# A change to a kernel

A Trainium2 kernel in Tile. Each change is traced through the code before it is run; then its result is given, and at the end why.

## The inputs

The reference program's inputs, by name, type and shape:

~~~text
L0_attn_x: float32 [1, 2048, 512]
L0_attn_w_qkv: float32 [1536, 512]
L0_attn_b_qkv: float32 [1536]
L0_attn_w_out: float32 [512, 512]
L0_attn_b_out: float32 [512]
L0_ffn_gate_W_packed: int32 [4096, 256]
L0_ffn_gate_scales: float32 [4096, 16]
L0_ffn_up_W_packed: int32 [4096, 256]
L0_ffn_up_scales: float32 [4096, 16]
L0_ffn_down_W_packed: int32 [512, 2048]
L0_ffn_down_scales: float32 [512, 128]
~~~

## The kernel

This version passes the check below. Parts that the changes do not touch are left out, as marked.

~~~python
import itertools
import math
from contextlib import ExitStack
import concourse.bass as bass
import concourse.tile as tile
from concourse import mybir
from concourse.masks import make_identity
from concourse._compat import with_exitstack
F32 = mybir.dt.float32
F16 = mybir.dt.float16
BF16 = mybir.dt.bfloat16
U32 = mybir.dt.uint32
I32 = mybir.dt.int32
AF = mybir.ActivationFunctionType
ALU = mybir.AluOpType
AX = mybir.AxisListType
P = 128
S = 2048
D = 512
H = 16
HD = 32
NT = S // P
NB = S // 512
NG = 8
NPAIR = H // 2
# ... lines 26 to 31 stand in the diff
    nc = tc.nc
    PSUM = bass.MemoryType.PSUM
    const = ctx.enter_context(tc.tile_pool(name="const", bufs=1))
    res = ctx.enter_context(tc.tile_pool(name="res", bufs=1))
    small = ctx.enter_context(tc.tile_pool(name="small", bufs=2))
    store = ctx.enter_context(tc.tile_pool(name="store", bufs=1, space=bass.MemoryType.DRAM))
    ps_one = ctx.enter_context(tc.tile_pool(name="ps_one", bufs=7, space=PSUM))
    ps_acc = ctx.enter_context(tc.tile_pool(name="ps_acc", bufs=1, space=PSUM))
    wts = ctx.enter_context(tc.tile_pool(name="wts", bufs=2))
    def weights(nm):
        return wts.tile([P, 7 * 512], F32, tag="w", name=nm)
    xquad = [res.tile([P, 4, D], F32, tag=f"xq{t}", name=f"xq{t}") for t in range(NT // 4)]
    xpair = [xquad[t // 2][:, 2 * (t % 2) : 2 * (t % 2) + 2, :] for t in range(NT // 2)]
    xs = [xpair[t // 2][:, t % 2, :] for t in range(NT)]
    def load_x(tb):
        for t in range(4 * tb, 4 * tb + 4):
# ... lines 48 to 57 left out
    class Norm:
        def __init__(
            self, phase, tb, t_out, temp, on_act=(0, 1, 2, 3), on_pool=(), moments_on_act=False, power=False
        ):
            nm = f"{phase}_{tb}"
            tiles = [xs[4 * tb + i] for i in range(4)]
# ... lines 64 to 66 left out
            if moments_on_act:
                total, square = column("total"), column("square")
                def sums():
                    for i in range(4):
                        nc.scalar.activation(temp(f"sum_{nm}_{i}"), tiles[i], AF.Identity, accum_out=total[:, i : i + 1])
                    nc.scalar.activation(total, total, AF.Identity, scale=-1.0 / D)
                def squares():
                    for i in range(4):
                        nc.scalar.activation(
                            temp(f"sq_{nm}_{i}"), tiles[i], AF.Square, bias=total[:, i : i + 1],
# ... lines 77 to 86 left out
            def scales():
                if power:
                    if moments_on_act:
                        nc.gpsimd.tensor_scalar(rstd, square, 1.0 / D, EPS, ALU.mult, ALU.add)
# ... lines 91 to 93 left out
                    if moments_on_act:
# ... lines 95 to 98 left out
                else:
                    nc.scalar.activation(rstd, mv[:, :, 1], AF.Sqrt, bias=eps)
# ... lines 101 to 104 left out
            xn = [None] * 4
            def normalize(i):
                xn[i] = temp(f"xn_{nm}_{i}")
                if i in on_act:
                    nc.scalar.activation(xn[i], tiles[i], AF.Identity, bias=nbias[:, i : i + 1], scale=rstd[:, i : i + 1])
                else:
                    eng = nc.gpsimd if i in on_pool else nc.vector
                    eng.tensor_scalar(xn[i], tiles[i], mv[:, i, 0:1], rstd[:, i : i + 1], ALU.subtract, ALU.mult)
            def transpose(i):
                xnv = xn[i].rearrange("t (jc p b) -> t jc b p", jc=2, b=2)
                pt = ps_one.tile([P, 4, P], F32, tag="one", name=f"pt_{nm}_{i}")
                for k in range(4):
                    nc.tensor.transpose(pt[:, k, :], xnv[:, k // 2, k % 2, :], ident)
                nc.scalar.copy(t_out[:, :, i * P : (i + 1) * P], pt)
# ... lines 119 to 123 left out
        def steps(self):
            first, second = self.moments
            def rest():
                second()
                self.scales()
            return [first, rest] + self.tiles()
# ... lines 130 to 132 left out
    def x_transposed(phase, tb):
        return res.tile([P, 4, 512], F32, tag=f"xT{tb}", name=f"xT_{phase}_{tb}")
    kept, kept_sums = {}, {}
    def ffn(phase, finish, behind, loads, ready=(), first_w=None):
        with tc.tile_pool(name=f"w{phase}", bufs=1) as wp, tc.tile_pool(name=f"dq{phase}", bufs=1) as dq, tc.tile_pool(
            name=f"act{phase}", bufs=1
        ) as ap:
            def load_codes(m, g, h):
                nm = f"{phase}_{m}_{g}_{h}"
                pk = dq.tile([P, 512], I32, tag="pk", name=f"pk_{nm}", bufs=2)
                sc = dq.tile([P, 512], F32, tag="sc", name=f"sc_{nm}", bufs=2)
                if m < 2:
                    cols = slice(256 * h, 256 * h + 256)
                    nc.sync.dma_start(out=pk.rearrange("p (c n) -> p c n", c=2), in_=packed[m][g][:, :, cols])
                    for c in range(2):
                        nc.sync.dma_start(
                            out=sc[:, bass.ts(c, 256)],
# ... lines 150 to 179 left out
            class Rows:
# ... lines 181 to 189 left out
                def steps(self, m):
                    w = self.w[:, m]
                    a11, a21, a12, a22, s3, s2, s4 = [w[:, i] for i in range(7)]
                    eng = nc.gpsimd
                    return dequant_steps(
                        m, self.g, self.h, *self.codes[m],
                        lambda b: w[:, :4, b, :],
                    ) + [
                        lambda: eng.tensor_tensor(s3, a11, a21, ALU.subtract),
                        lambda: eng.tensor_tensor(s2, a22, s3, ALU.subtract),
                        lambda: eng.tensor_tensor(a21, a21, a22, ALU.add),
                        lambda: eng.tensor_tensor(s4, a12, s2, ALU.subtract),
                    ]
                def keep(self):
                    keep((self.g, self.h), self.flat)
                def inner_sums(self):
                    key = self.g, self.h
                    kept_sums[key] = store.tile([P, 4, 7, P], F32, tag=f"kept_sums_{key}", name=f"kept_sums_{key}")
                    steps = []
# ... lines 209 to 227 left out
            xT, xsum = {}, {}
            def token_sums(tp):
                eng = nc.vector
# ... lines 231 to 234 left out
                t3, t2, t4 = [t[:, i] for i in range(3)]
# ... lines 236 to 241 left out
            def token_factors(tp):
                b1, b2, t = xT[2 * tp], xT[2 * tp + 1], xsum[tp]
                b11, b21, t1, b22 = b1[:, 0:2, :], b1[:, 2:4, :], b2[:, 0:2, :], b2[:, 2:4, :]
                t3, t2, t4 = [t[:, i] for i in range(3)]
# ... lines 246 to 255 left out
            def slot(g, rows, tp, sums, fill, rate, groups=()):
# ... lines 257 to 271 left out
                for m, done in ((0, gelu), (1, gated)):
# ... lines 273 to 277 left out
                    for i in ORDER:
                        ps = ps_one.tile([P, 512], F32, tag="one", name=f"{names[m]}{i}_{nm}")
# ... lines 280 to 313 left out
            def down_pieces(g, tp, wd, inter):
# ... lines 315 to 317 left out
                eng, parts = (nc.gpsimd, 2) if phase == 1 else (nc.vector, 1)
# ... lines 319 to 329 left out
                b11, t1, b21, b22, t3, t2, t4 = [wd[:, i] for i in range(7)]
                b = [None, b11, b21, b22, t4, t1, t2, t3]
                u = {}
                def piece(i, q):
                    nm = f"{phase}_{g}_{tp}_{q}"
                    ps = ps_one.tile([P, 2, 256], F32, tag="one", name=f"po{i}_{nm}")
                    for j in range(2):
                        for k in range(2):
                            nc.tensor.matmul(
                                ps[:, j, :], lhsT=a[i][:, k, bass.ts(2 * q + j, P)], rhs=b[i][:, k, :],
                                start=(k == 0), stop=(k == 1),
                            )
                    x1, x2 = xpair[4 * tp + q], xpair[4 * tp + 2 + q]
                    x11, x12, x21, x22 = [x_[:, :, h : h + 256] for x_ in (x1, x2) for h in (0, 256)]
                    def from_bank(dst, other):
                        stt(dst, ps, 0.5, other, ALU.mult, ALU.add)
                    adder = nc.vector if (g, tp, q) == (NG - 1, 1, 1) else nc.gpsimd
                    def add(dst, other):
                        adder.tensor_tensor(dst, dst, other, ALU.add)
                    def done(second, half, x_):
                        if g == NG - 1:
                            finish(8 * tp + 2 * q + 4 * second, half, x_)
                    def copied(key, bufs):
                        u[key, q] = ap.tile([P, 2, 256], F32, tag=f"d{key}", name=f"d{key}_{nm}", bufs=bufs)
                        nc.scalar.mul(u[key, q], ps, 0.5)
                    if i == 1:
                        copied(2, 2)
                    elif i == 2:
                        from_bank(x11, x11)
                        add(x11, u[2, q])
                        done(0, 0, x11)
                    elif i == 4:
                        from_bank(x21, x21)
                    elif i == 6:
                        from_bank(u[2, q], u[2, q])
                    elif i == 5:
                        copied(4, 1)
                        from_bank(x22, x22)
                        add(u[4, q], u[2, q])
                    elif i == 7:
                        from_bank(u[2, q], u[2, q])
                        add(x21, u[2, q])
                        done(1, 0, x21)
                        add(x22, u[2, q])
                        done(1, 1, x22)
                    else:
                        from_bank(u[4, q], u[4, q])
                        add(x12, u[4, q])
                        done(0, 1, x12)
                order = [(i, q) for q in range(2) for i in (1, 2, 4)] + [(i, q) for q in range(2) for i in (6, 5, 7, 3)]
                return sums, [lambda i=i, q=q: piece(i, q) for i, q in order]
            def down_steps(wd, g):
                steps = []
                for c in range(2):
                    steps += dequant_steps(2, g, c, *load_codes(2, g, c), lambda b, c=c: wd[:, 2 * c : 2 * c + 2, b, :])
                b11, b12, b21, b22, t3, t2, t4 = [wd[:, i] for i in range(7)]
                eng = nc.gpsimd
# ... lines 387 to 395 left out
            def normed(nm):
                return ap.tile([P, D], F32, tag="xn", name=nm, bufs=2)
# ... lines 398 to 401 left out
            if phase == 1:
# ... lines 403 to 409 left out
                n1 = Norm(
                    "f1", 1, xT[1], lambda nm: ap.tile([P, D], F32, tag=tags.pop(), name=nm, bufs=2),
# ... lines 412 to 431 left out
            fill = ([], [])
            for g in range(NG):
# ... lines 434 to 457 left out
                fill = down_pieces(g, 0, wd, [first[0], last[0]])
# ... lines 459 to 471 left out
                fill = down_pieces(g, 1, wd, [first[1], last[1]])
# ... lines 473 to 487 left out
    NP = len(problems) // 2
# ... lines 489 to 515 left out
    def second_ffn(finish, ready, slots):
        with tc.tile_pool(name="w2", bufs=1) as wp, tc.tile_pool(name="act2", bufs=1) as ap:
# ... lines 518 to 530 left out
            class Tokens:
# ... lines 532 to 537 left out
                def sums(self, x):
                    t3, t2, t4 = [self.ys[:, x, k, :] for k in range(3)]
# ... lines 540 to 543 left out
                def inner(self, t, eng=nc.vector):
# ... lines 545 to 549 left out
                    t3, t2, t4 = [self.ys[:, 2 * t : 2 * t + n, k, :] for k in range(3)]
# ... lines 551 to 561 left out
                def factors(self, i):
                    x = (None, 0, 1, 3, 6, 2, 5, 4)[i]
                    v = self.operand(x)
                    t1, t2, t3, t4 = self.sums(x)
                    return [None, v[:, 0, :256], v[:, 1, :256], v[:, 1, 256:], t4, t1, t2, t3]
            outs = {}
            def pair(n, tokens, pieces, hooks):
# ... lines 569 to 572 left out
                def bank(k):
                    return ps_one.tile([P, 2, 256], F32, tag="one", name=f"{k}_{nm}")
# ... lines 575 to 590 left out
                step = 0
# ... lines 592 to 627 left out
            def recombine(n):
                sums, gelus, gated = [], [], []
                half = n // NP
                for g, h, i in pair_of(n):
# ... lines 632 to 634 left out
                    def done(row, second, t, g=g, h=h):
                        gelus.append(lambda: nc.scalar.activation(t[:, 0, :], t[:, 0, :], AF.Gelu_apprx_tanh))
                        def gate():
                            key = half, g, h, second
                            if key not in inter:
                                inter[key] = ap.tile(
                                    [P, 2, 512], F32, tag=f"i{h}{second}", name=f"inter_f2_{half}_{g}_{h}_{second}",
                                    bufs=1 if h == second == 1 else 2,
# ... lines 643 to 670 left out
            def down(half, g):
# ... lines 672 to 684 left out
                def piece(i, q):
# ... lines 686 to 692 left out
                    ps = banks[key]
# ... lines 694 to 737 left out
            class Later:
# ... lines 739 to 749 left out
                def scales(self):
                    eng = nc.gpsimd
# ... lines 752 to 760 left out
                def transpose(self, i):
                    xnv = self.x[i].rearrange("t (jc p b) -> t jc b p", jc=2, b=2)
                    pt = ps_one.tile([P, 4, P], F32, tag="one", name=f"pt_later_{i}")
                    for k in range(4):
                        nc.tensor.transpose(pt[:, k, :], xnv[:, k // 2, k % 2, :], ident)
                    nc.scalar.copy(self.tiles[i // 4][:, :, (i % 4) * P : (i % 4 + 1) * P], pt)
# ... lines 767 to 770 left out
            def at(half, n, step, *steps):
                hooks.setdefault((half * NP + n, step), []).extend(steps)
# ... lines 773 to 796 left out
            t3, t2, t4, _ = outer_sums(*ready, nc.vector)
# ... lines 798 to 801 left out
            at(1, 0, 1, t2)
# ... lines 803 to 813 left out
            pieces = []
            for n in range(2 * NP + 1):
                mine = {k: hooks.pop((n, k), []) for k in range(7)}
                sums, gelus, gated = recombine(n - 1) if n else ([], [], [])
                for k, steps in zip((2, 5, 6) if n == NP else (1, 4, 6), (sums, gelus, gated)):
                    mine[k] = steps + mine[k]
                if n == 2 * NP:
                    pieces.pop(0)()
                    for f in sums + gelus:
                        f()
                    for piece in (pieces.pop(0), pieces.pop(1)):
                        piece()
                    for f in gated + down_sums[:2]:
                        f()
                    for piece in (pieces.pop(0), pieces.pop(0)):
                        piece()
                    for f in down_sums[2:]:
                        f()
                    for piece in pieces:
                        piece()
                    break
                if n + 4 < 2 * NP:
                    mine[6].append(call(fetch, slot(n + 4), pair_of(n + 4)))
                due = n % 7
                plan = [[], []]
                if pieces:
                    for k, f in enumerate(down_sums):
                        if due == (1, 1, 2, 3)[k]:
                            mine[(2, 5, 2, 2)[k]].append(f)
                    take = {NP - 1: 2, NP: 3, 2 * NP - 1: 1}.get(n, (1, 1, 2, 2, 2, 2, 4)[due])
                    mid = (take + 1) // 2
                    plan = [pieces[:mid], pieces[mid:take]]
                    del pieces[:take]
                pair(n, tokens, plan if any(plan) else None, mine)
                if n == NP + 6:
                    for q in range(2):
                        residual[q] = res.tile([P, 4, D], F32, tag=f"xq{q}", name=f"xq_second_{q}")
                        nc.sync.dma_start(out=residual[q].rearrange("p t n -> p (t n)"), in_=away[:, q, :])
                if due == 6:
                    assert len(pieces) == {NP - 1: 2, 2 * NP - 1: 3}.get(n, 0)
                    down_sums, new = down(n // NP, n % NP // 7)
                    pieces += new
    def attention(xT, xT_f, wqk_wv, next_w):
        with tc.tile_pool(name="aw", bufs=1) as aw, tc.tile_pool(name="qk", bufs=1) as qkp, tc.tile_pool(
            name="pp", bufs=4
        ) as pp, tc.tile_pool(name="an", bufs=2) as an:
            wqk_sb, wv_sb, bv_sb = qkv_views(wqk_wv)
            wo_bo = weights("wo_bo")
            wo_sb = wo_bo[:, : 4 * D].rearrange("p (u n) -> p u n", u=4)
            bo_sb = wo_bo[:, 4 * D : 5 * D]
            mrow = wo_bo[:, 5 * D :].bitcast(BF16)
# ... lines 865 to 869 left out
            nc.gpsimd.memset(mask_f, 0.0)
            nc.gpsimd.affine_select(
                out=mask_f[:, 3 * P :], in_=mask_f[:, 3 * P :], compare_op=ALU.is_ge, fill=MASKED, base=0,
                pattern=[[-1, P]], channel_multiplier=1,
            )
            mask_k = aw.tile([P, P], F32, tag="mask_k", name="mask_k")
            nc.gpsimd.memset(mask_k, 0.0)
            nc.gpsimd.affine_select(
                out=mask_k, in_=mask_k, compare_op=ALU.is_ge, fill=MASKED, base=0, pattern=[[1, P]], channel_multiplier=-1
            )
            bqk_sb = aw.tile([P, 2, NQ], F32, tag="bqk", name="bqk_sb")
            nc.sync.dma_start(out=bqk_sb, in_=bqk)
            nc.sync.dma_start(out=wo_sb, in_=wo)
# ... lines 883 to 932 stand in the diff
                    nc.tensor.matmul(
                        po, lhsT=attnT[u][:, bass.ts(t, P)], rhs=wo_sb[:, u, :], start=True, stop=True
                    )
                    nc.vector.tensor_tensor(xs[t], po, xs[t], ALU.add)
                return [lambda t=t: piece(t) for t in range(NT)]
            def quadrant(p, a):
                r = 2 * (p % 2) + a
                return slice(HD * r, HD * r + HD)
            later, divisions = [], {}
            def at(steps, piece):
                divisions.setdefault(now + steps, []).append(piece)
            pending, avs = [], [None]
            def run_later(now):
                while later and later[0][0] <= now:
                    later.pop(0)[1]()
            def around(g, whole, diagonal):
                n = len(whole) if g + 1 < NB else len(whole) // 2
                return whole[:n] + diagonal + whole[n:]
            def maxima(p):
                q, k = qT[(p // 2) % 2], kT[(p // 2) % 2]
                for g in range(NB):
                    parts = an.tile([P, 2, 4, g + 1], F32, tag=f"parts{g}", name=f"parts_{p}_{g}")
                    whole = [(i, kb) for i in range(4) for kb in range(g)]
                    steps = around(g, whole, [(i, g) for i in (3, 2, 1, 0)])
                    for i, kb in steps:
                        n = 512 if kb < g else (i + 1) * P
                        ps = [None, None]
                        def matmuls(a):
                            r = quadrant(p, a)
                            ps[a] = ps_one.tile([P, 512], F32, tag="one", name=f"pm_{p}_{g}_{i}_{kb}_{a}")
                            nc.tensor.matmul(
                                ps[a][:, :n], lhsT=q[r, bass.ts(4 * g + i, P)], rhs=k[r, kb * 512 : kb * 512 + n],
                                start=True, stop=True,
                            )
                        def rest(a, now):
                            most, scores = parts[:, a, i, kb : kb + 1], ps[a][:, :n]
                            if kb == g:
                                nc.vector.tensor_tensor_reduce(
                                    scores, scores, mask_f[:, 512 - n :], 1.0, MASKED, ALU.add, ALU.max, accum_out=most
                                )
                            else:
                                nc.vector.tensor_reduce(most, scores, AX.X, ALU.max)
                            if a == 1 and (i, kb) == steps[-1]:
                                finish(now)
# ... lines 977 to 983 stand in the diff
                                nc.gpsimd.tensor_copy(piece, left)
                                if j < 2:
                                    nxt = an.tile([P, 2, 4], F32, tag=f"left{j}", name=f"left{j}_{p}_{g}")
# ... lines 987 to 998 stand in the diff
            attnT = {}
            def attend(p, width):
                if p % 2 == 0:
                    attnT[p // 2] = an.tile([P, S], F32, tag="attnT", name=f"attnT_{p // 2}", bufs=3)
                dst = attnT[p // 2]
                def order(g):
                    return around(g, list(range(4 * g)), list(range(4 * g, 4 * g + 4)))
                def columns(product, operand, off, **kw):
                    for a in range(2):
                        for h in range(2):
                            group = slice(HD * (2 * a + h), HD * (2 * a + h) + HD)
                            if off <= h * P:
                                dst_ = avs[0][group, product, :].rearrange("p (x n) -> p x n", x=2)
                                rhs = operand[:, a, :].rearrange("p (x y n) -> p x y n", x=2, y=2)[:, :, h, :]
                            elif off <= (2 + h) * P:
# ... lines 1014 to 1017 left out
                            lhsT = ones_f if product else kw["v"][:, HD * a : HD * a + HD]
# ... lines 1019 to 1021 left out
                two, summing, summed = [], [], []
                def denominators():
                    for operand, off in summed.pop(0):
                        columns(1, operand, off)
                def values(g, n, off, pt):
                    c = order(g)[n]
                    if n == 0:
                        avs[0] = ps_acc.tile([P, 2, 256], F32, tag="acc", name=f"av_{p}_{g}")
                    columns(0, pt, off, v=vals[:, c, p % 4, :], start=(n == 0))
                    last = n + 1 == len(order(g))
                    if (n > 0 and n % 2 == 0) or last:
                        denominators()
                    if last:
# ... lines 1035 to 1041 stand in the diff
                            for r in range(4):
                                nc.sync.dma_start(out=flat[r : r + 1, :], in_=both[HD * r : HD * r + 1, 1, :])
                            nc.sync.dma_start(out=packs, in_=flat.rearrange("a (j n) -> (a j) n", j=4))
                        def inverse():
                            nc.vector.reciprocal(packs, packs)
                            back = store.tile([4, 256], F32, tag=f"back{g % 2}", name=f"back_{p}_{g}")
                            nc.sync.dma_start(out=back.rearrange("a (j n) -> (a j) n", j=4), in_=packs)
                            for r in range(4):
                                nc.sync.dma_start(out=rc[HD * r : HD * r + HD, :], in_=back[r].partition_broadcast(HD))
                        def chunk(j):
                            n = slice(j // 2 * P, j // 2 * P + P)
                            if j % 2 == 0:
                                nc.vector.reciprocal(rc[:, n], both[:, 1, n])
                            for a in range(2):
                                r = slice(HD * (2 * a + j % 2), HD * (2 * a + j % 2) + HD)
                                nc.gpsimd.tensor_tensor(
                                    dst[quadrant(p, a), bass.ts(4 * g + j, P)], both[r, 0, n], rc[r, n], ALU.mult
                                )
                        def divided(a, h):
                            r = slice(HD * (2 * a + h), HD * (2 * a + h) + HD)
                            to = dst[quadrant(p, a), bass.ts(g, 512)].rearrange("p (x y n) -> p x y n", x=2, y=2)[:, :, h, :]
                            x_, y_ = [v.rearrange("p (x n) -> p x n", x=2) for v in (both[r, 0, :], rc[r, :])]
                            nc.gpsimd.tensor_tensor(to, x_, y_, ALU.mult)
                        if direct:
                            for j in range(4):
                                at(2 + j, lambda j=j: chunk(j))
                        else:
                            at(4, inverse)
                            when = ((9, 10, 11, 12), (12, 13, 14, 15), (9, 10, 11, 12), (10, 10, 11, 11))[g]
                            for k in range(4):
                                at(when[k], lambda k=k: divided(k // 2, k % 2))
                def step(g, n, copied):
                    c = order(g)[n]
# ... lines 1075 to 1090 stand in the diff
                        r = rows_of(a)
                        nc.tensor.matmul(
                            ps[a][:, off:],
                            lhsT=k[r, bass.ts(c, P)],
                            rhs=q[r, g * 512 + off : (g + 1) * 512],
                            start=False, stop=True,
                        )
                    def rest():
                        pt = pp.tile([P, 2, 512], F32, tag="pt", name=f"pt_{p}_{g}_{c}")
# ... lines 1100 to 1115 stand in the diff
                        if plain[1] > off:
                            nc.scalar.activation(own, own, AF.Exp, scale=scale)
                        two.append((pt, off))
                        pending.append(lambda args=(g, n, off, pt): values(*args))
                    def tail():
                        while summing:
                            summing.pop(0)()
                        if n % 2 == 1:
                            (one, off_1), (other, off_2) = two
                            two.clear()
                            if n + 1 == len(order(g)) or off_1 == 2 * P:
# ... lines 1127 to 1133 stand in the diff
                                    for a, eng in enumerate(engines):
                                        eng.tensor_tensor(s[:, a, off_2:], one[:, a, off_2:], other[:, a, off_2:], ALU.add)
                                summed.append([(s, off_1)])
                                if off_2:
                                    summing.append(add)
                                else:
                                    add()
                        if len(pending) > 2:
                            pending.pop(0)()
                    return maxrows, matmuls, rest, tail, c >= 4 * g
                for g in range(NB):
                    for n in range(0, len(order(g)), width):
                        yield [step(g, n + i, i > 0) for i in range(width)]
            now = 0
            def spread(*lists):
                out = [[] for _ in range(NB)]
                for pieces in lists:
                    n = len(pieces) // NB
                    for g in range(NB):
                        out[g] += pieces[n * g : n * g + n]
                return out
            def block_of(n):
                return max(g for g in range(NB) if STARTS[g] <= n)
            def after_step(diagonal, fill):
                nonlocal now
                now += 1
                run_later(now)
                for step in divisions.pop(now, ()):
                    step()
                if diagonal:
# ... lines 1164 to 1200 stand in the diff
                if p == 5:
# ... lines 1202 to 1208 stand in the diff
                    o2, o3 = project_out(2), project_out(3)
                    fills = [o2[:4], o2[4:8], o2[8:12] + o3[:4], []]
                    for i in range(4):
                        extra.setdefault(STARTS[3] + i, []).append(o3[4 + i])
                    for tb in range(2):
                        xT_f.append(x_transposed("f2", tb))
                        norm = Norm(
                            "f2", tb, xT_f[tb], lambda nm: an.tile([P, D], F32, tag="xn", name=nm), (), power=True
                        )
# ... lines 1218 to 1229 stand in the diff
                    for a in range(2):
                        for maxrows, *_ in steps:
                            maxrows(a)
                        if other:
                            other[0](a)
                    for a in range(2):
                        for _, matmuls, *_ in steps:
                            matmuls(a)
                    if other:
                        other[1](0, now)
                    for _, _, rest, _, _ in steps:
                        rest()
                    if other:
                        other[1](1, now)
                    for _, _, _, tail, _ in steps:
                        tail()
                    for *_, diagonal in steps:
                        after_step(diagonal, fill)
                        for step in extra.get(n, ()):
                            step()
                        n += 1
            assert not later
            xT_f += [x_transposed("f2_sums", tb) for tb in (2, 3)]
            t3, t2, _, _ = outer_sums(*xT_f, nc.vector)
            for step in (t3, t2, outer_sums(*xT_f, nc.gpsimd)[3]):
                step()
            while pending:
                pending.pop(0)()
            for when in sorted(divisions):
                for step in divisions[when]:
                    step()
            for step in inner_first(xT_f[0], xT_f[3]):
                step()
            for piece in o2[12:] + o3[8:12]:
                piece()
            for piece in o3[12:]:
                piece()
    xT_a, xT_f, early = [], [], {}
    def norms_behind(temp):
        for tb in range(2):
            xT_a.append(x_transposed("a", tb))
        a, b = [Norm("a", tb, xT_a[tb], temp) for tb in range(2)]
        tiles = staggered(a, b)
        tiles[1].append(b.moments[1])
        tiles[2].append(b.scales)
# ... lines 1275 to 1278 left out
    def qkv_views(t):
        wqk_sb = t[:, : 2 * D].rearrange("p (j k n) -> p j k n", j=2, k=4)
        return wqk_sb, t[:, 2 * D : 6 * D].rearrange("p (k n) -> p k n", k=4), t[:, 6 * D :]
    def load_qkv():
        early["qkv"] = t = weights("wqk_wv")
        wqk_sb, wv_sb, bv_sb = qkv_views(t)
        nc.sync.dma_start(out=wqk_sb, in_=wqk[0])
        nc.sync.dma_start(out=wv_sb, in_=wv)
        nc.sync.dma_start(out=bv_sb, in_=bv.partition_broadcast(P))
# ... lines 1288 to 1293 left out
    def store_out(t, half, x_):
        rows = out[t * P : (t + 2) * P, half * 256 : half * 256 + 256]
# ... lines 1296 to 1309 left out
):
# ... lines 1311 to 1320 left out
    layout = {
        "x": np.asarray(L0_attn_x).reshape(S, D),
# ... lines 1323 to 1326 left out
        "down_codes": np.asarray(L0_ffn_down_W_packed).T.reshape(NG, 2, P, D).transpose(0, 2, 1, 3),
        "down_scales": np.asarray(L0_ffn_down_scales).T.reshape(NG, 2, 8, D),
        "wqk": wqkv[: 2 * D].reshape(2, NQ, P, 2, P, 2).transpose(1, 4, 0, 3, 5, 2).reshape(NQ, P, 2, 4, P),
        "bqk": bqkv[: 2 * D].reshape(2, NQ, P).transpose(2, 0, 1),
        "wv": wqkv[2 * D :].reshape(D, 2, P, 2).transpose(2, 1, 3, 0).reshape(P, 4, D),
        "bv": bqkv[2 * D :],
        "wo": np.asarray(L0_attn_w_out).T.reshape(4, P, D).transpose(1, 0, 2),
# ... lines 1334 to 1341 left out
    out = nc.dram_tensor("out_0", (S, D), F32, kind="ExternalOutput").ap()
# ... lines 1343 to 1351 left out
~~~

## The check

Each version is built for the chip and then run in the instruction-level simulator with its race detector on. The run must end, and the outputs must be finite and agree with the reference within bounds. A version can fail by a data race, a semaphore race, a deadlock, NaN or inf, wrong values, a read of memory that it has not written, or a refusal by the build. The simulator fills memory that was never written with NaN and refuses most reads of bytes that still belong to an earlier tile. Tile gives a tile its slot at its first write; tiles of one tag take their slots in the order in which the code first writes them, while other ready work may be reordered; a deadlock over slots is found when the kernel is built. The race detector takes semaphore waits and drains, with what follows from them, as order. Queue order serves between TensorE's matmuls and transposes, except in the row-tile case below; on another engine it does not order a compute instruction's write after an earlier compute instruction's read, whatever the distance. It also counts as data races, when nothing orders them, two engines on one PSUM bank and 32-partition quadrant, reads included; two matmuls from different row tiles of one tiling mode into one bank and quadrant; and two Pool instructions in which different Q7 cores both read or both write the same 16 partitions, the cores being counted from each operand's start partition. A wait on an engine's compute instruction covers its earlier compute instructions. Most reads of SBUF or PSUM bytes last written under another tensor's name are refused, padding included.

## Change 1, to the kernel above

~~~diff
--- before.py
+++ after.py
@@ -26,6 +26,7 @@
 NQ = H // 4
 EPS = 1e-5
 STARTS = (0, 4, 12, 24)
+DOUBLE = (0, NPAIR - 1)
 MASKED = -1e30
 @with_exitstack
 def macaron_kernel(ctx: ExitStack, tc: tile.TileContext, x, packed, scales, wqk, bqk, wv, bv, wo, bo, out):
@@ -883,50 +884,74 @@
             nc.sync.dma_start(out=bo_sb, in_=bo.partition_broadcast(P))
             qT = [qkp.tile([P, S], F32, tag=f"qT{i}", name=f"qT{i}") for i in range(2)]
             kT = [qkp.tile([P, S], F32, tag=f"kT{i}", name=f"kT{i}") for i in range(2)]
-            split = [qkp.tile([P, 4, 64], BF16, tag=f"split{i}", name=f"split{i}") for i in range(2)]
+            split = [qkp.tile([P, 4, 64], BF16, tag=f"split{i}", name=f"split{i}") for i in range(4)]
             for t in split:
                 nc.gpsimd.memset(t, 0.0)
             dens = [qkp.tile([P, 256], F32, tag=f"den{i}", name=f"den{i}") for i in range(2)]
             vals = qkp.tile([P, NT, NPAIR // 2, 2 * HD], F32, tag="vals", name="vals")
             ones_f = aw.tile([P, HD], F32, tag="ones_f", name="ones_f")
             nc.gpsimd.memset(ones_f, 1.0)
+            copies = [an.tile([P, S], F32, tag="attnT", name=f"copy{i}", bufs=3) for i in range(2)]
+            mcopy = [an.tile([P, D], F32, tag="xn", name=f"mcopy{i}").bitcast(BF16) for i in range(2)]
             def normed(nm):
                 return an.tile([P, D], F32, tag="both", name=nm)
             norms = []
             for tb in (2, 3):
                 xT.append(x_transposed("a", tb))
-                norms += Norm("a", tb, xT[tb], normed).steps()
-            def project_qk(u):
+                norms += Norm("a", tb, xT[tb], normed, moments_on_act=tb == 3, power=tb == 3).steps()
+            def joined(pieces):
+                def whole(units):
+                    for f in units:
+                        f()
+                return [lambda units=units: whole(units) for units in pieces]
+            def project_qk(u, bank=None):
                 w = wqk_sb
                 def piece(tb, j):
-                    ps = ps_one.tile([P, 512], F32, tag="one", name=f"pqk_{u}_{j}_{tb}")
-                    for k in range(4):
-                        nc.tensor.matmul(ps, lhsT=w[:, j, k, :], rhs=xT[tb][:, k, :], start=(k == 0), stop=(k == 3))
-                    bias = bqk_sb[:, j, u : u + 1]
-                    if j == 0 or u == 0:
-                        nc.scalar.activation((qT, kT)[j][u % 2][:, bass.ts(tb, 512)], ps, AF.Identity, bias=bias)
-                    else:
-                        nc.vector.tensor_scalar(kT[u % 2][:, bass.ts(tb, 512)], ps, bias, None, ALU.add)
-                return [lambda tb=tb, j=j: piece(tb, j) for tb in range(NB) for j in range(2)]
-            def project_v(half):
+                    ps = []
+                    def unit(k):
+                        if k == 0:
+                            pool, tag = bank(2 * tb + j) if bank else (ps_one, "one")
+                            ps.append(pool.tile([P, 512], F32, tag=tag, name=f"pqk_{u}_{j}_{tb}"))
+                        nc.tensor.matmul(
+                            ps[0], lhsT=w[:, j, k, :], rhs=xT[tb][:, k, :], start=(k == 0), stop=(k == 3)
+                        )
+                        if k == 3:
+                            bias = bqk_sb[:, j, u : u + 1]
+                            if j == 0 or u < 2:
+                                nc.scalar.activation(
+                                    (qT, kT)[j][u % 2][:, bass.ts(tb, 512)], ps[0], AF.Identity, bias=bias
+                                )
+                            else:
+                                nc.vector.tensor_scalar(kT[u % 2][:, bass.ts(tb, 512)], ps[0], bias, None, ALU.add)
+                    return [lambda k=k: unit(k) for k in range(4)]
+                return [piece(tb, j) for tb in range(NB) for j in range(2)]
+            def project_v(half, bank=None):
                 def piece(t2):
-                    ps = ps_one.tile([P, 2, 256], F32, tag="one", name=f"pv_{half}_{t2}")
-                    for i in range(2):
+                    ps = []
+                    def unit(n):
+                        if n == 0:
+                            pool, tag = bank(t2) if bank else (ps_one, "one")
+                            ps.append(pool.tile([P, 2, 256], F32, tag=tag, name=f"pv_{half}_{t2}"))
+                        i = n // 2
                         t = 2 * t2 + i
-                        for k in range(4):
+                        for k in (2 * (n % 2), 2 * (n % 2) + 1):
                             nc.tensor.matmul(
-                                ps[:, i, :],
+                                ps[0][:, i, :],
                                 lhsT=xT[t // 4][:, k, (t % 4) * P : (t % 4 + 1) * P],
                                 rhs=wv_sb[:, k, bass.ts(half, 256)],
                                 start=(k == 0),
                                 stop=(k == 3),
                             )
-                    for i in range(2):
-                        nc.vector.tensor_tensor(
-                            vals[:, 2 * t2 + i, :, :].rearrange("p h d -> p (h d)"), ps[:, i, :],
-                            bv_sb[:, bass.ts(half, 256)], ALU.add,
-                        )
-                return [lambda t2=t2: piece(t2) for t2 in range(NT // 2)]
+                        if n < 3:
+                            return
+                        both = vals[:, 2 * t2 : 2 * t2 + 2, :, :].rearrange("p t h d -> p t (h d)")
+                        if half == 0:
+                            nc.scalar.copy(both, ps[0])
+                        for i in range(2):
+                            eng, src = (nc.gpsimd, both) if half == 0 else (nc.vector, ps[0])
+                            eng.tensor_tensor(both[:, i, :], src[:, i, :], bv_sb[:, bass.ts(half, 256)], ALU.add)
+                    return [lambda n=n: unit(n) for n in range(4)]
+                return [piece(t2) for t2 in range(NT // 2)]
             def project_out(u):
                 def piece(t):
                     po = ps_one.tile([P, 512], F32, tag="one", name=f"pp_{u}_{t}")
@@ -977,7 +1002,7 @@
                         def finish(now):
                             nmax = an.tile([P, 2, 4], F32, tag="nmax", name=f"nmax_{p}_{g}")
                             nc.vector.tensor_reduce(nmax, parts, AX.X, ALU.max, negate=True)
-                            sp = split[g % 2]
+                            sp = split[g % 2 + 2 * (p == 1)]
                             left = nmax
                             for j in range(3):
                                 piece = sp.rearrange("p i (a c) -> p a i c", c=HD)[:, :, :, j]
@@ -987,12 +1012,15 @@
                                     nc.gpsimd.tensor_tensor(nxt, left, piece, ALU.subtract)
                                     left = nxt
                             def rows(g=g, sp=sp):
-                                halves = (p % 2,) if p + 1 < NPAIR else (0, 1)
+                                halves = (0, 1) if p in DOUBLE else (p % 2,)
                                 h = slice(64 * halves[0], 64 * halves[-1] + 64)
                                 row = ps_one.tile([P, 512], BF16, tag="one", name=f"row_{p}_{g}")
                                 for b in range(4):
                                     for i in halves:
                                         nc.tensor.transpose(row[64 * i : 64 * i + 64, bass.ts(b, P)], sp[:, b, :], identb)
+                                if p == 0:
+                                    nc.scalar.copy(mcopy[g // 2][64:, bass.ts(g % 2, 512)], row[64:, :])
+                                    h = slice(0, 64)
                                 nc.scalar.copy(mrow[h, bass.ts(g, 512)], row[h, :])
                             later.append((now + (6 if g + 1 == NB else 3), rows))
                         yield matmuls, rest, kb == g
@@ -1035,7 +1063,7 @@
                         both = an.tile([P, 2, 256], F32, tag="both", name=f"both_{p}_{g}")
                         nc.scalar.copy(both, avs[0])
                         rc = dens[g % 2]
-                        direct = p == NPAIR - 1
+                        direct = p in DOUBLE
                         if not direct:
                             flat = store.tile([4, 256], F32, tag=f"flat{g % 2}", name=f"flat_{p}_{g}")
                             packs = an.tile([16, 64], F32, tag="packs", name=f"packs_{p}_{g}")
@@ -1075,16 +1103,17 @@
                     off = max(0, c - 4 * g) * P
                     ps = [None, None]
                     i = 0 if copied else (p // 2) % 2
-                    q, k = qT[i], kT[i]
+                    q, k = (qT[i], kT[i]) if p or not copied else copies
                     def rows_of(a):
-                        return slice(HD * a, HD * a + HD) if copied else quadrant(p, a)
+                        return quadrant(p + copied, a)
                     def maxrows(a):
                         r = rows_of(a)
                         ps[a] = ps_one.tile([P, 512], F32, tag="one", name=f"ps_{p}_{g}_{c}_{a}")
+                        m, at_ = (mrow, g) if p or not copied else (mcopy[g // 2], g % 2)
                         nc.tensor.matmul(
                             ps[a][:, off:],
                             lhsT=ones_b[r.start : r.start + 3, :],
-                            rhs=mrow[r.start : r.start + 3, g * 512 + off : (g + 1) * 512],
+                            rhs=m[r.start : r.start + 3, at_ * 512 + off : (at_ + 1) * 512],
                             start=True, stop=False,
                         )
                     def matmuls(a):
@@ -1100,16 +1129,17 @@
                         scale = 1.0 / math.sqrt(HD)
                         plain = [off, off]
                         if c >= 4 * g:
-                            plain[1] = off + P
-                            own = pt[:, 1, off : off + P]
-                            nc.vector.tensor_tensor(
-                                ps[0][:, off : off + P], ps[0][:, off : off + P], mask_k, ALU.add
-                            )
-                            nc.scalar.copy(own, ps[1][:, off : off + P])
-                            nc.gpsimd.affine_select(
-                                out=own, in_=own, compare_op=ALU.is_ge, fill=MASKED, base=0,
-                                pattern=[[1, P]], channel_multiplier=-1,
-                            )
+                            for a in range(2 if p in DOUBLE else 1):
+                                own = ps[a][:, off : off + P]
+                                nc.vector.tensor_tensor(own, own, mask_k, ALU.add)
+                            if p not in DOUBLE:
+                                plain[1] = off + P
+                                own = pt[:, 1, off : off + P]
+                                nc.scalar.copy(own, ps[1][:, off : off + P])
+                                nc.gpsimd.affine_select(
+                                    out=own, in_=own, compare_op=ALU.is_ge, fill=MASKED, base=0,
+                                    pattern=[[1, P]], channel_multiplier=-1,
+                                )
                         for a in range(2):
                             if plain[a] < 512:
                                 nc.scalar.activation(pt[:, a, plain[a] :], ps[a][:, plain[a] :], AF.Exp, scale=scale)
@@ -1127,7 +1157,7 @@
                                 summed.append([(one, off_1), (other, off_2)])
                             else:
                                 s = pp.tile([P, 2, 512], F32, tag="sum", name=f"sum_{p}_{g}_{n}", bufs=2)
-                                engines = (nc.vector if p + 1 == NPAIR else nc.gpsimd, nc.gpsimd)
+                                engines = (nc.vector if p in DOUBLE else nc.gpsimd, nc.gpsimd)
                                 def add():
                                     if off_1 < off_2:
                                         engines[0].tensor_copy(s[:, :, off_1:off_2], one[:, :, off_1:off_2])
@@ -1164,37 +1194,49 @@
                     for _ in range(-(-len(fill[0]) // fill[1])):
                         fill[0].pop(0)()
                     fill[1] -= 1
-            qk, v = project_qk(0), project_v(0)
-            for piece in qk[:4]:
+            def bank(n):
+                return (ps_acc, "acc") if n % 2 == 0 else (ps_one, "one")
+            qk, v, following = project_qk(0, bank), project_v(0, bank), project_qk(1, bank)
+            for piece in joined(qk[:2]):
                 piece()
                 for step in norms[:3]:
                     step()
                 del norms[:3]
-            fill = qk[4:6] + v[:2] + qk[6:8] + v[2:]
-            for n, (matmuls, rest, diagonal) in enumerate(maxima(0)):
+            def second_group():
+                nc.sync.dma_start(out=wqk_sb, in_=wqk[1])
+                for src, dst in zip((qT, kT), copies):
+                    nc.sync.dma_start(out=dst[64:, :], in_=src[0][:64, :])
+            units = []
+            for piece in qk[2:6] + v[:2] + qk[6:] + [second_group] + v[2:] + following[:6]:
+                units += piece if isinstance(piece, list) else []
+                if piece is second_group:
+                    units.append(lambda f=units.pop(): (f(), second_group()))
+            for n, pair in enumerate(zip(maxima(0), maxima(1))):
                 for a in range(2):
-                    matmuls(a)
+                    for matmuls, _, _ in pair:
+                        matmuls(a)
                 for a in range(2):
-                    rest(a, now)
+                    for _, rest, _ in pair:
+                        rest(a, now)
                 now += 1
+                for f in units[: 3 if n < 3 else 2]:
+                    f()
+                del units[: 3 if n < 3 else 2]
                 run_later(now)
-                for step in norms[:2]:
+                for step in norms[:3]:
                     step()
-                del norms[:2]
+                del norms[:3]
                 if 12 <= n < 12 + NT:
                     nc.gpsimd.tensor_tensor(xs[n - 12], xs[n - 12], bo_sb, ALU.add)
-                if n >= 4 and (n - STARTS[block_of(n)]) % (block_of(n) + 1) == 0:
-                    fill.pop(0)()
-            assert not fill
+            assert not units
             plan = {
-                0: lambda: spread(project_qk(1)),
-                2: lambda: spread(project_qk(2)),
+                0: lambda: [[], following[6], following[7], []],
+                2: lambda: spread(joined(project_qk(2))),
                 3: lambda: spread(project_out(0)),
-                4: lambda: spread(project_v(1)[2:] + [lambda: None] * 2, project_qk(3)),
+                4: lambda: spread(joined(project_v(1))[2:] + [lambda: None] * 2, joined(project_qk(3))),
                 5: lambda: spread(project_out(1)),
             }
             refill = {1: 2, 3: 3}
-            nc.sync.dma_start(out=wqk_sb, in_=wqk[1])
             for p in range(NPAIR):
                 if p in refill:
                     nc.sync.dma_start(out=wqk_sb, in_=wqk[refill[p]])
@@ -1202,7 +1244,7 @@
                     next_w()
                 fills = plan[p]() if p in plan else [[] for _ in range(NB)]
                 if p == 4:
-                    for piece in project_v(1)[:2]:
+                    for piece in joined(project_v(1)[:2]):
                         piece()
                 extra = {}
                 if p + 1 == NPAIR:
@@ -1218,12 +1260,12 @@
                         for i, step in enumerate(norm.steps()):
                             after = ((0, 1, 4, 5, 6, 6, 7, 8, 9, 10), (3, 4, 9, 10, 11, 12, 12, 13, 14, 15))[tb][i]
                             extra.setdefault(STARTS[3] + after, []).append(step)
-                ahead = maxima(p + 1) if p + 1 < NPAIR else iter(())
+                ahead = iter(()) if p in DOUBLE else maxima(p + 1)
                 if p + 2 == NPAIR:
                     for t in (qT, kT):
                         nc.sync.dma_start(out=t[0][0:64, :], in_=t[1][64:128, :])
                 n = 0
-                for steps in attend(p, 2 if p + 1 == NPAIR else 1):
+                for steps in attend(p, 2 if p in DOUBLE else 1):
                     if n in STARTS:
                         fill = [fills[STARTS.index(n)], 4]
                     other = next(ahead, None)
~~~

### Trace

1. Hunks in order.
 - `DOUBLE = (0, NPAIR - 1)`, that is pairs 0 and 7.
 - `split` grows from 2 to 4 tiles of 512 B per partition. `copies` takes two `attnT` slots, `mcopy` two `xn` slots. Norm tb 3 moves to ACT moments with `power`.
 - `project_qk` and `project_v` become lists of four units, with optional banks from `ps_acc`/`acc`.
 - `finish` picks `split[g % 2 + 2 * (p == 1)]`; `rows` for p=0 writes `mcopy[64:]` and `mrow[0:64]`.
 - `direct` holds for p=0 too.
 - `step` reads `copies`/`mcopy` for p=0 copied steps.
 - Diagonal masks of pairs 0 and 7 are both added in PSUM by Vector.
 - `engines` for p=0 becomes Vector plus Pool.
 - The prologue zips `maxima(0)` with `maxima(1)` and drains `units`; plan 0 runs `following[6]` and `following[7]`.
 - `ahead` is empty and width is 2 for pair 0.

2. Does `assert not units` hold? Pieces are 4 + 2 + 2 + 6 + 6 = 20, so 80 units; `second_group` is folded into the last unit of qk[7]. Trips are 4+8+12+16 = 40. Units taken: 3·3 + 37·2 = 83 ≥ 80. It holds.

3. Are projections written before `maxima` reads them? Trip 0 needs tb 0, done by `joined(qk[:2])`. Trip 4 needs qT tb 1 (units 1-4), and kT tb 1 (units 5-8) at trip 8; 9 units are done after trip 2. Trip 12 needs qk[4] and trip 20 needs qk[5] (units 9-16); by trip 11 the count is 27. Trip 24 needs qk[6] and trip 30 needs qk[7] (units 25-32), finished in trip 14. Closed.

4. Is xT[2] written before qk[4] reads it? The `after` tuples give ten entries per `norm.steps()`. Six steps run beside `qk[:2]`, then three per trip: 12 after trip 1. Unit 9 runs in trip 2. Norm tb 3 needs 20 and has 21 after trip 4, while qk[6] starts at unit 25. Both orders hold. With `moments_on_act`, the default `on_act=(0, 1, 2, 3)` keeps `normalize` off `mv`, and the `power` branch has an explicit moments-on-ACT line. The lines making `nbias` are left out.

5. Copied rows. `second_group` runs after every qk piece is emitted and writes `dst[64:, :]` from `src[0][:64, :]`. A copied p=0 step uses `quadrant(1, a)`: rows 64-95 and 96-127, all columns written. For p=7 copied, `quadrant(8, a)` gives rows 0-63, as the old `HD * a`. Both operands and the row-maxima rows start at the same partition, so the two matmuls into one bank stay in one row tile.

6. Row maxima. For p=0 `rows` fills both halves of `row`; `mcopy[g // 2][64:, bass.ts(g % 2, 512)]` is within 1024 BF16 columns, as 512 F32 bitcast gives 1024. The step reads `m[r.start : r.start + 3, at_ * 512 + off : ...]` at 64 or 96: written. `maxima(1)` writes only `mrow[64:]`, which `attend(0)` does not read. `maxima(2)` overwrites `mrow[0:64]` beside `attend(1)`, after pair 0. For g=3, `finish` at now=39 defers to 45, five attend steps in, before step 24. Closed.

7. Do two interleaved `finish` calls share a `split`? p=0 uses 0 and 1, p=1 uses 2 and 3. All four get `memset` before use, so the padding columns entering the transpose are finite. `parts{g}` and `nmax` have two buffers for two users.

8. `attnT` slots: two copies and attnT_0 fill three. attnT_1 first writes at pair 2, after the copies' last read in pair 0. attnT_3 at pair 6 follows `project_out(0)` in pair 3. `mcopy` leaves `xn` long before the f2 norms. No cycle.

9. PSUM in the prologue: four score tiles, at most one open projection and a row tile: six of seven `one` slots. `project_v` finishes i=0 in units 0-1 before i=1's start in unit 2. The Trainium skill's PSUM page says a first matmul clears bits, not data, over the bank, so the completed half survives.

10. The p=0 fill: does an `acc` projection collide with `avs`? `following[6]` was built with `bank(6)`, hence `(ps_acc, "acc")`, bufs=1. With width 2 and `len(pending) > 2`, g=1 steps (2,3) emit values(1,0) and values(1,1), first writing av_0_1. Steps (4,5) are diagonal and then run units 0 and 1: pqk_1_0_3 is first written in `acc` while values(1,4) to values(1,7) are still to come. The program order crosses two lives of one slot.

11. Is that a cycle? pqk_1_0_3 waits for release of av_0_1. That release needs values(1,7) and `nc.scalar.copy(both, avs[0])`. Those need exp tiles of g=1 and `vals`, none of which reads pqk_1_0_3 or the qT[1] it fills. The next `acc` tile, av_0_2, comes behind pqk in tag order and is not needed by av_0_1. Other ready work may be scheduled past a first write that lacks its slot, so the later av_0_1 matmuls can go first; pqk then runs, its ACT evacuation frees the bank, av_0_2 follows. qT[1] tb 3 is first read by `maxima(2)` in pair 1. No dependency closes a loop, provided the scheduler passes the blocked matmul on the same engine. `following[7]` has n=7, a `one` slot, one of seven.

12. Could `pt` (four buffers) close a loop with the delayed av_0_2? New `pt` tiles wait for older values; those wait for av_0_2, which waits for pqk, which waits for av_0_1. values(1,6) and (1,7) read pts already made, and their sums use pts of g=1. The chain runs backward only.

13. Direct division at p=0: `chunk` reads `both[r, 0, n]` and `rc[r, n]` at the same start, writes `dst[quadrant(0, a)]`, 32 partitions each. Each operand's Pool cores count from its start, so in these calls every 32-row block is taken by the first two cores; later `divided` calls use the same shape. `dens` is filled by Vector or DMA, not Pool. Likely closed.

14. Masks: `own = ps[a][...]` plus `mask_k` on Vector has one PSUM input and a 4-byte write, legal per the Trainium skill's PSUM page. With `plain[1] = off`, Exp covers the whole range. Pool touches SBUF only: `both` in `project_v(0)` is in `vals`, after ACT's copy, and half 1 reads PSUM on Vector.

15. WAR on `wqk_sb`: `second_group` loads group 1 after the last qk unit; `following` comes next, and refill 2 is at p=1, after `following[7]` in pair 0 g=2. Space growth is 1 KiB; the total cannot be formed.

16. Weighing: bytes, rows and counts agree. The riskiest new access is pqk_1_0_3 in the single `acc` slot inside av_0_1's life; it closes because av_0_1's remaining matmuls depend on nothing of pqk. A build deadlock is the leading alternative, then space. The forecast is a pass.

Verdict before the run: it passes the check (chance of passing: 70 in 100).

### Result

The version deadlocked.

~~~text
DeadlockException: Deadlock detected!
Tile pqk_1_0_3_7109 (needed by I-7110, InstMatmult from kernel.py::915) is waiting for a slot of tag 'acc' of pool 'ps_acc' (bufs=1); all of that tag's slots are held by av_0_1_7055.
If the tiles on a line above must be live at the same time, raise bufs= for their tag or give some of them another tag.
  line 1386, in kernel: with tile.TileContext(nc) as tc:
~~~

## Trying a fix

Steps 10 and 11 already found the crossing of pqk_1_0_3_7109 with av_0_1_7055 in the single slot of tag 'acc' (bufs=1). The run refutes their condition that I-7110 could be passed. `project_qk(1, bank)` sets it off; only piece 6 outlives the prologue there, so it alone needs a 'one' slot.

~~~diff
--- before.py
+++ after.py
@@ -1197,5 +1197,6 @@
             def bank(n):
                 return (ps_acc, "acc") if n % 2 == 0 else (ps_one, "one")
-            qk, v, following = project_qk(0, bank), project_v(0, bank), project_qk(1, bank)
+            qk, v = project_qk(0, bank), project_v(0, bank)
+            following = project_qk(1, lambda n: bank(n) if n < 6 else (ps_one, "one"))
             for piece in joined(qk[:2]):
                 piece()
~~~

After the prologue only the av tiles use 'acc' in `attention`, and each ends its matmuls before the next begins. In pair 0 the projection adds one 'one' tile to four score tiles, five of seven; the row tiles deferred to 45 come before the first fill unit. No space is added. What remains is a fault that the build deadlock hid: a race in the new copies, the left-out lines of Norm, or a space total. A pass is likelier. Chance of passing: 77 in 100.

The patched version passed the check.

The run confirms that moving `pqk_1_0_3` to `ps_one` removes the overlap in the one `acc` slot; the patched version was not run on a chip. The patch cures the fault for the check and gives up only that borrowed bank. "only piece 6 outlives the prologue there" is loose to the point of false: `following[7]` does too, but its odd index already takes `one`. No other such place is printed.

## Why change 1 failed

The deciding point is that `pqk_1_0_3`, which borrows the only slot of `acc`, is first written, in code order, before the last use of its holder `av_0_1`. The build's message names the two tiles and the slot; the printed lines show no data loop, so the scheduler's exact closing edge stays open. Before the change, in the printed lines of `attention`, only the `av` tiles used `acc`, and their matmuls and copies followed one another.

On a chip. The build stops while the instructions are being ordered, so no program exists and nothing reaches a chip.

The trace in hindsight. Step 11 went wrong. It closed the right suspicion with "Other ready work may be scheduled past a first write that lacks its slot", adding "provided the scheduler passes the blocked matmul on the same engine", and never tested that proviso. Permission to reorder is no promise that the holder's later matmuls on the same engine are reached. Step 10 had already counted values(1,4) to values(1,7) behind the borrower's first write; with `bufs=1` in the `ps_acc` line, that was the warning. Step 12 built on the same proviso, and step 16 closed on the same argument without naming it.

Step 10 also said `following[6]` "was built with `bank(6)`". Only the function is passed at construction; `pool, tag = bank(2 * tb + j) if bank else (ps_one, "one")` runs in unit 0. The tag comes out the same, so this slip did not decide the case. The patched version chooses by index in the function that it passes, so it does not depend on when the call runs.

Step 9 counted one row tile in the prologue, but the `rows` pieces of pairs 0 and 1 fall due in the same trip, so the bound is seven of seven `one` slots. This did not decide the case either.

The counts in steps 2 to 4 hold: 80 units against 83 taken, 27 after trip 11, and 21 norm steps after trip 4.

To carry over. When work split into units borrows a tag whose slots may all be held, as is easy with `bufs=1`, write out the emitted order and check whether the last use of the holder whose slot it needs comes before the borrower's first write. If it does not, do not close the case by assuming that the scheduler will carry later matmuls of the same engine past the blocked one.
